# A change to a kernel

A Trainium2 kernel in raw Bass for eight cores. Each change is traced through the code before it is run; then its result is given, and at the end why.

## The inputs

From the reference program:

~~~python
kernel_name = 'mk_adaln_d1_jaxref_1024_29e85e'
def setup_inputs(seed: int = 0):
    np.random.seed(seed)
    _w = jnp.asarray
    def _L0_attn_setup():
        import jax, jax.numpy as jnp
        import numpy as np
        B, S, D_IN, D_H = (8, 2048, 1024, 1024)
        LR = 0.01
        key = jax.random.key(seed)
        ks = jax.random.split(key, 6)
        return {'in_seq': jax.random.normal(ks[0], (B, S, D_IN), jnp.float32), 'theta_K': jax.random.normal(ks[1], (D_H, D_IN), jnp.float32) * 0.02, 'theta_V': jax.random.normal(ks[2], (D_H, D_IN), jnp.float32) * 0.02, 'theta_Q': jax.random.normal(ks[3], (D_H, D_IN), jnp.float32) * 0.02, 'W0': jax.random.normal(ks[4], (D_H, D_H), jnp.float32) * 0.02, 'b0': jnp.zeros((D_H,), jnp.float32)}
    _L0_attn_in = _L0_attn_setup()
    def _L0_ffn_setup():
        import jax, jax.numpy as jnp
        import numpy as np
        TOP_K = 2
        key = jax.random.key(seed)
        ks = jax.random.split(key, 8)
        B, S, H, F, E = (1, 1024, 1024, 1024, 8)
        Fs = 2 * F
        s = lambda k, shape, scale: jax.random.normal(k, shape, dtype=jnp.float32) * scale
        return {'x': s(ks[0], (B, S, H), 1.0), 'router_w': s(ks[1], (H, E), 0.02), 'gate_w': s(ks[2], (E, H, F), 0.02), 'up_w': s(ks[3], (E, H, F), 0.02), 'down_w': s(ks[4], (E, F, H), 0.02), 'shared_gate_w': s(ks[5], (H, Fs), 0.02), 'shared_up_w': s(ks[6], (H, Fs), 0.02), 'shared_down_w': s(ks[7], (Fs, H), 0.02)}
    _L0_ffn_in = _L0_ffn_setup()
    _L0_c = _w((lambda *s: np.random.randn(*s).astype(np.float32) * 0.05)(4, 1024))
    _L0_wmod = _w((lambda *s: np.random.randn(*s).astype(np.float32) * 0.05)(1024, 6 * 1024) * (1024 ** -0.5))
    _d = {
        "L0_attn_in_seq": _L0_attn_in["in_seq"],
        "L0_attn_theta_K": _L0_attn_in["theta_K"],
        "L0_attn_theta_V": _L0_attn_in["theta_V"],
        "L0_attn_theta_Q": _L0_attn_in["theta_Q"],
        "L0_attn_W0": _L0_attn_in["W0"],
        "L0_attn_b0": _L0_attn_in["b0"],
        "L0_ffn_router_w": _L0_ffn_in["router_w"],
        "L0_ffn_gate_w": _L0_ffn_in["gate_w"],
        "L0_ffn_up_w": _L0_ffn_in["up_w"],
        "L0_ffn_down_w": _L0_ffn_in["down_w"],
        "L0_ffn_shared_gate_w": _L0_ffn_in["shared_gate_w"],
        "L0_ffn_shared_up_w": _L0_ffn_in["shared_up_w"],
        "L0_ffn_shared_down_w": _L0_ffn_in["shared_down_w"],
        "L0_c": _L0_c,
        "L0_wmod": _L0_wmod,
    }
    _x0 = _d["L0_attn_in_seq"]
    _d["L0_attn_in_seq"] = jax.random.normal(jax.random.fold_in(jax.random.key(seed), 1), (4, 4096, 1024), dtype=_x0.dtype)
    del _x0
    return _d
~~~

## The kernel

This version passes the check below. Parts that the changes do not touch are left out, as marked.

~~~python
import numpy as np
import ml_dtypes
from contextlib import ExitStack
import concourse.bass as bass
import concourse.mybir as mybir
from concourse.bass_utils import run_bass_kernel_spmd
F32 = mybir.dt.float32
BF16 = mybir.dt.bfloat16
U32 = mybir.dt.uint32
AF = mybir.ActivationFunctionType
ALU = mybir.AluOpType
AX = mybir.AxisListType
P = 128
D = 1024
DT = 8
LR = 0.01
EPS = 1e-5
STEP = 2 * LR / D
# ... lines 19 to 26 left out
def ap(t, offset, dims):
    return bass.AP(t, offset, dims)
class Chain:
    def __init__(self, eng, sem):
        self.eng, self.sem, self.n = eng, sem, 0
    def then(self, ins):
        ins.then_inc(self.sem, 1)
        self.n += 1
    def wait(self):
        self.eng.wait_ge(self.sem, self.n)
# ... lines 37 to 42 left out
def build_schedule(NPRE, NG):
    NS, NBK = NG // 2, (NG + 3) // 4
# ... lines 45 to 51 left out
    def norm_of(g):
        return [("ln", g), ("xn", g), ("x", g)]
    def update(s, dt):
        return [("u", s, dt), ("wa", s, dt), ("wc", s, dt)]
    out += [("gr", 0), ("kt", 0, 0), ("n", 0, 0), ("gr", 1), ("n", 0, 1), ("kt", 0, 1), ("n", 0, 2), ("vrow",)]
    if own(0):
        out += [("n", 0, 3), ("kt", 1, 0), ("n", 0, 4), ("kt", 1, 1), ("v", 0, 0, 0), ("n", 0, 5), ("v", 0, 0, 1)]
        out += [("n", 0, 6), ("v", 0, 0, 2), ("n", 1, 0), ("v", 0, 0, 3), ("n", 1, 1), ("qcol",)]
# ... lines 60 to 80 stand in the diff
        grad, fill = [[] for _ in range(2)], [[] for _ in range(DT)]
        def norm(g, i):
            (grad[1] if i < 2 else fill[i - 2]).append(("ln", g))
            fill[i - 1].append(("xn", g))
            fill[i].append(("x", g))
# ... lines 86 to 122 left out
        for i in range(8):
            if not own(0) and 1 <= s < 5 and i == 6:
                fill[i] += [("zero", s - 1)]
            if own(0) and s == 6:
                fill[i] += [("r5", i)]
            if own(0) and s == 7 and i < 4:
                fill[i] += [("r5", 8 + 2 * i), ("r5", 9 + 2 * i)]
        if own(0) and s == 7:
            fill[6] += [("bc", 5, 0)]
            fill[7] += [("bc", 5, 1)]
        if NPRE and s == 3:
            fill[5] += [("qcol",)]
# ... lines 135 to 157 stand in the diff
        elif own(s):
            if first:
                out += [("qg", s)]
            out += [("kw1", s, 0), ("g", s, 0), ("kw1", s, 1), ("sc", s), ("qw", s, 0), ("o", s, 0)] + grad[0]
            out += [("g", s, 1), ("qw", s, 1), ("o", s, 1)] + grad[1]
        else:
            out += [("kw1", s, 0), ("g", s, 0), ("kw1", s, 1), ("sc", s)]
            out += [("v", s + 1, 0, 0)] + grad[0] + [("g", s, 1), ("v", s + 1, 0, 1)] + grad[1]
        if last:
            break
        for dt in range(DT):
# ... lines 169 to 179 left out
            out += fill[dt]
# ... lines 181 to 184 left out
        out += [("kw", s + 1, et) for et in range(DT - 2, DT)]
    g = NG - 2
    out += [("l2a", g + 1), ("l2b", g), ("gu", 0), ("er", NS - 2), ("gu", 1), ("l2c", g), ("l2b", g + 1), ("gu", 2),
# ... lines 188 to 195 stand in the diff
        if step[2] < DT - 1:
            return []
        return ["p_rhs", "p_rhs", "e_rhs0", "e_rhs1"]
    if kind == "n":
        return ["p_n", "v_nB"] + (["a_nT"] if step[2] < 6 else [])
    return {
        "ln": ["v_var", "a_rstd"], "xn": ["v_xn"], "x": ["p_x", "a_x"], "k": ["p_k", "a_k"], "q": ["p_q", "a_q"],
        "gr": ["p_gr", "v_gr"], "qg": ["p_qg", "v_qg"],
        "kt": ["p_kt", "a_kt"], "sc": ["p_rhs", "p_rhs", "e_rhs0", "e_rhs1"], "g": ["p_g", "p_g", "e_G0", "e_G1"],
# ... lines 205 to 211 left out
def count_signals(sched):
    total, at = {}, {}
    for step in sched:
# ... lines 215 to 221 left out
def place_banks(SCHED, AT):
    bank, before, held = {}, {}, [[], []]
    n = 0
    for step in SCHED:
        kind = step[0]
        if kind in FREED_BY:
# ... lines 228 to 248 left out
        self.total, self.at = count_signals(self.sched)
        self.bank, self.before = place_banks(self.sched, self.at)
ROLES = (Role(0, SPLIT // P, 640), Role(SPLIT // P, (SEQ - SPLIT) // P, 512))
def build_program():
# ... lines 253 to 256 left out
    d_wmod = nc.dram_tensor("wmod", [D, 6 * D], F32, kind="ExternalInput")
# ... lines 258 to 269 left out
    d_zero = nc.dram_tensor("zero", [P, D], BF16, kind="ExternalInput")
# ... lines 271 to 281 left out
    with ExitStack() as octx:
        E = octx.enter_context
        def sem(name):
            return E(nc.semaphore(name))
        S = {name: sem(name) for name in sorted(set(ROLES[0].total) | set(ROLES[1].total))}
        ld_role = sem("ld_role")
        ld_const, ld_vb = sem("ld_const"), sem("ld_vb")
        ld_wm = [sem(f"ld_wm{i}") for i in range(MODS)]
        ld_row = [sem(f"ld_row{i}") for i in range(4)]
        ld_thV, ld_Qrw = (sem(n) for n in ("ld_thV", "ld_Qrw"))
        ld_w0, ld_thK = ([sem(f"ld_{n}{i}") for i in range(2)] for n in ("w0", "thK"))
        ld_x, ld_xp = [sem("ld_x0"), sem("ld_x1")], [sem(f"ld_xp{i}") for i in range(1, 4)]
        ld_xe = [sem("ld_xe0"), sem("ld_xe1")]
        st_x2, st_h2 = [sem("st_x2_0"), sem("st_x2_1")], [sem("st_h2_0"), sem("st_h2_1")]
        st_gb = sem("st_gb")
        ld_h2T = [sem(f"ld_h2T{i}") for i in range(3)]
        st_hx = [sem(f"st_hx{i}") for i in range(3)]
        ld_g = [sem("ld_g0"), sem("ld_g1")]
        ld_u = [sem("ld_u0"), sem("ld_u1")]
        ld_d = [sem("ld_d0"), sem("ld_d1")]
        ld_hx = sem("ld_hx")
        ld_x2 = [sem(f"ld_x2_{i}") for i in range(RING)]
        st_ring = [sem(f"st_ring{i}") for i in range(RING)]
        ld_yg = [sem(f"ld_yg{i}") for i in range(6)]
        ld_z = [sem(f"ld_z{i}") for i in range((OWN_MAX + 3) // 4)]
        st_out = sem("st_out")
        p_xT, p_g2, p_u2, p_y = (sem("p_" + n) for n in ("xT", "gate", "up", "y"))
        a_own, a_c, a_init, a_W0, a_xT, a_g2 = (sem("a_" + n) for n in ("own", "c", "init", "W0", "xT", "gate"))
# ... lines 310 to 316 stand in the diff
            return E(nc.sbuf_tensor(name, shape, dt))
        s_ident = T("s_ident", [P, P], BF16)
        s_role = T("s_role", [1, 1], U32)
# ... lines 320 to 337 left out
        with ExitStack() as xctx:
            xb = xctx.enter_context(nc.sbuf_tensor("xb", [P, D], F32))
        h2x = T("h2x", [P, 2 * D], BF16)
        with ExitStack() as actx:
            def TA(name, shape, dt):
                return actx.enter_context(nc.sbuf_tensor(name, shape, dt))
            thK = TA("s_thK", [P, DT * D], BF16)
            thQ = TA("s_thQ", [P, DT * D], BF16)
            hft, Kft, rowstg = [None, None], [None, None], [None, None]
            for y in range(2):
                with ExitStack() as rctx:
                    rowstg[y] = rctx.enter_context(nc.sbuf_tensor(f"rowstg{y}", [P, 2 * 2 * D], F32))
# ... lines 350 to 367 left out
            tmpo = TA("tmpo", [P, D], F32)
# ... lines 369 to 372 left out
            ga_bc = TA("ga_bc", [P, D], F32)
            cb_bc = TA("cb_bc", [P, D], F32)
            sb_bc = TA("sb_bc", [P, D], F32)
# ... lines 376 to 388 left out
            with ExitStack() as rctx:
                rowstg2 = rctx.enter_context(nc.sbuf_tensor("rowstg2", [P, 2 * D], F32))
# ... lines 391 to 398 left out
            xn = TA("xn", [P, D], BF16)
            silc = TA("silc", [P, DT], F32)
# ... lines 401 to 405 left out
        with ExitStack() as bctx:
            def TB(name, shape, dt):
                return bctx.enter_context(nc.sbuf_tensor(name, shape, dt))
            w0g = TB("w0g", [P, DT * D], BF16)
# ... lines 410 to 425 left out
        with ExitStack() as zctx:
            zb0 = zctx.enter_context(nc.sbuf_tensor("zb0", [P, 8 * D], F32))
            zctx.enter_context(nc.sbuf_tensor("under_z", [P, 4 * DT * D], BF16))
            zb1 = zctx.enter_context(nc.sbuf_tensor("zb1", [P, 4 * D], F32))
        def x_rows(g):
# ... lines 431 to 442 stand in the diff
            NS, NBK, NSEG = NG // 2, (NG + 3) // 4, NE * REG
            SCHED, TOTAL, AT, BANK, BEFORE = r.sched, r.total, r.at, r.bank, r.before
            h2hi, w1g = pair[NBK % 2], pair[1 - NBK % 2]
            wG, wU, wD = (w0g, w1g), (w0u, w1u), (w0d, w1d)
            def own(s):
                return 2 * s >= NPRE
            def after(eng, name, *step):
                eng.wait_ge(S[name], AT[name, step])
# ... lines 451 to 511 left out
            def last_block(i, jh):
                return ap(rowstg[0], 2 * D * i + 128 + jh * D, [[4 * D, P], [256, 4], [1, 128]])
            def row_sums(row):
                return {2: ga_bc, 3: sb_bc, 4: cb_bc, 5: tmpo}[row]
            def row_half(row, jh):
                if row == 5 and not NPRE:
                    return last_block(1, jh)
# ... lines 519 to 529 stand in the diff
                for step in SCHED:
                    kind, arg = step[0], step[1:]
                    if step in (("kw", 0, DT - 1), ("es", NPRE // 2)):
                        {"kw": lambda: t.wait_ge(ld_vb, 64), "es": lambda: t.wait_ge(a_init, 2)}[kind]()
                    if kind == "x":
                        b = At[BANK[step, 0]]
                        after(t, "v_xn", "xn", arg[0])
# ... lines 537 to 540 left out
                    elif kind == "colc":
                        b = A[BANK[step, 0]]
                        t.wait_ge(v_mod, DT)
# ... lines 544 to 547 left out
                        m.then_inc(S["p_col"], 1)
                    elif kind == "cols":
                        b = A[BANK[step, 0]]
                        t.wait_ge(v_mod, 2 * DT)
# ... lines 552 to 555 left out
                        m.then_inc(S["p_col"], 1)
# ... lines 557 to 580 left out
                        m.then_inc(S["p_qc"], 1)
                    elif kind == "bc":
                        row, jh = arg
# ... lines 584 to 593 stand in the diff
                    elif kind == "k0":
                        for dt in range(DT):
                            t.wait_ge(S["v_thK"], dt + 1)
                            if dt == 0:
                                after(t, "a_x", "x", 3)
                            for et in K0_ENDS:
                                m = t.matmul(K0[et][:, 0:512], thK[:, dt * D + et * P:dt * D + (et + 1) * P],
                                             hft[0][:, dt * 512:(dt + 1) * 512], start=(dt == 0), stop=(dt == DT - 1))
                                if dt == DT - 1:
                                    m.then_inc(S["p_k"], 1)
# ... lines 604 to 821 left out
            def gate_up(t, k, fj):
                kind, i, u = BLK[k][0], BLK[k][1], UNIT[k]
                n = DT * k + fj
                if fj == 0:
                    if FIRST[u] == k:
                        t.wait_ge(ld_g[u % 2], 16 * (u // 2 + 1))
# ... lines 828 to 925 left out
            def scalar_prog(s_, own_, flag_reg):
                for step in SCHED:
                    kind, arg = step[0], step[1:]
                    if kind == "ln":
                        after(s_, "v_var", "ln", arg[0])
                        own_.then(s_.activation(lnt[:, 14:15], lnt[:, 13:14], AF.Ln, bias=EPS))
                        own_.wait()
                        s_.activation(lnt[:, 15:16], lnt[:, 14:15], AF.Exp, scale=-0.5).then_inc(S["a_rstd"], 1)
# ... lines 934 to 945 stand in the diff
                    elif kind == "zero":
                        i = arg[0]
                        s_.dma_start(ap(d_hx, 2 * i * CAP * D, [[ZR * D, CAP // ZR], [CAP * D, 2], [1, ZR * D]]),
                                     ap(d_zero, 0, [[0, CAP // ZR], [0, 2], [1, ZR * D]])).then_inc(ld_const, 16)
                    elif kind == "vrow":
                        for jh in range(2):
# ... lines 952 to 963 stand in the diff
                            s_.wait_ge(ld_w0[dt // 4], 16)
                        s_.copy(Wbf[:, dt * D:(dt + 1) * D], WT[:, dt * D:(dt + 1) * D]).then_inc(a_W0, 1)
                    elif kind == "k" or kind == "q":
# ... lines 967 to 974 stand in the diff
                        o = et * 512 + lo
                        if step == ("k", 0, 6):
                            s_.wait_ge(S["v_kc"], 1)
                        s_.activation(dst[:, o:o + n], A[BANK[step, 0]][:, 0:n], AF.Identity,
                                      bias=bias[:, et:et + 1]).then_inc(S["a_" + kind], 1)
                    elif kind == "k0e":
                        for et in K0_ENDS[0::2]:
                            s_.activation(Kft[0][:, et * 512:(et + 1) * 512], K0[et][:, 0:512], AF.Identity,
# ... lines 983 to 997 left out
                    elif kind == "g":
                        s, cc = arg
                        for jh in range(2 if own(s) else 1):
                            s_.wait_ge(S["p_g"], AT["p_g", step] - 1 + jh)
                            o = cc * D + jh * 512
                            s_.activation(Gsb[:, o:o + 512], U[jh][:, 0:512], AF.Identity,
                                          scale=-STEP).then_inc(S[f"e_G{jh}"], 1)
# ... lines 1005 to 1011 left out
                    elif kind == "l2a":
# ... lines 1013 to 1015 left out
                        own_.wait()
                        s_.activation(l[:, 15:16], l[:, 14:15], AF.Exp, scale=-0.5).then_inc(S["a_rstd2"], 1)
# ... lines 1018 to 1085 left out
            def vector_prog(v, own_, flag_reg):
                def moments(x, l, done):
                    v.bn_stats(l[:, 0:6], x[:, 0:512])
                    own_.then(v.bn_stats(l[:, 6:12], x[:, 512:1024]))
                    own_.wait()
                    v.bn_aggr(l[:, 12:14], l[:, 0:12]).then_inc(done, 1)
                for step in SCHED:
                    kind, arg = step[0], step[1:]
                    if kind == "ln":
# ... lines 1095 to 1100 stand in the diff
                        moments(t_[:, o:o + D], lnt, S["v_var"])
                    elif kind == "xn":
                        g = arg[0]
# ... lines 1104 to 1106 left out
                        t_, o = x_place(g, NPRE)
                        v.tensor_scalar(xn[:, :], t_[:, o:o + D], lnt[:, 12:13], lnt[:, 15:16],
                                        op0=ALU.subtract, op1=ALU.mult).then_inc(S["v_xn"], 1)
                    elif kind == "mc" or kind == "ms":
                        dt, a_ = arg[0], cb_bc if kind == "mc" else sb_bc
                        n = dt if kind == "mc" else DT + dt
                        if n == 0:
                            v.wait_ge(a_c, 1)
                        v.wait_ge(ld_wm[n % MODS], 16 * (n // MODS + 1))
                        w = wmb[:, (n % MODS) * D:(n % MODS + 1) * D]
                        if dt == 0:
                            v.tensor_scalar_mul(a_[:, :], w, silc[:, 0:1]).then_inc(v_mod, 1)
                        else:
# ... lines 1120 to 1142 stand in the diff
                        row, dt = arg
                        n, acc = MOD_ROWS.index(arg), row_sums(row)
                        v.wait_ge(ld_row[n % 2], 16 * (n // 2 + 1))
                        w = x2b[:, (n % 2) * D:(n % 2 + 1) * D]
                        if dt == 0:
                            v.tensor_scalar_mul(acc[:, :], w, silc[:, 0:1]).then_inc(v_mod, 1)
                        else:
                            v.wait_ge(v_mod, 2 * DT + MOD_ROWS.index((row, dt - 1)) + 1)
                            v.scalar_tensor_tensor(acc[:, :], w, silc[:, dt:dt + 1], acc[:, :],
                                                   op0=ALU.mult, op1=ALU.add).then_inc(v_mod, 1)
                    elif kind == "colc":
# ... lines 1154 to 1158 left out
                        own_.wait()
# ... lines 1160 to 1170 left out
                    elif kind == "k0e":
                        v.wait_ge(S["v_kc"], 1)
                        for et in K0_ENDS[1::2]:
                            v.wait_ge(S["p_k"], K0_ENDS.index(et) + 1)
# ... lines 1175 to 1190 left out
                    elif kind == "bc":
# ... lines 1192 to 1200 left out
                        if not NPRE and row == 2 and jh == 1:
                            after(v, "v_bc", *step)
                            own_.then(v.tensor_scalar(tmpo[:, :], dst[:, :], 0.0, 0.5, op0=ALU.is_ge, op1=ALU.subtract))
                            own_.wait()
                            own_.then(v.scalar_tensor_tensor(dst[:, :], dst[:, :], 4.0, tmpo[:, :],
                                                             op0=ALU.mult, op1=ALU.mult))
                            own_.wait()
                            v.scalar_tensor_tensor(dst[:, :], dst[:, :], 0.5, tmpo[:, :],
                                                   op0=ALU.max, op1=ALU.mult).then_inc(bounded, 1)
                    elif kind == "gr":
# ... lines 1211 to 1222 left out
                        own_.wait()
# ... lines 1224 to 1274 left out
                    elif kind == "o":
# ... lines 1276 to 1294 left out
                        v.tensor_add(x2, x2, tmpo[:, :]).then_inc(S["v_x2"], 1)
# ... lines 1296 to 1311 left out
                    elif kind == "l2c":
# ... lines 1313 to 1318 left out
                        own_.wait()
                        v.scalar_tensor_tensor(h2m[:, (c16 % 3) * D:(c16 % 3 + 1) * D], tmpo[:, :],
                                               lnt2[:, g % 2 * 16 + 15:g % 2 * 16 + 16], sb_bc[:, :], op0=ALU.mult, op1=ALU.add).then_inc(S["v_h2"], 1)
                    elif kind == "er":
# ... lines 1323 to 1326 left out
                        own_.wait()
# ... lines 1328 to 1331 left out
                        own_.wait()
# ... lines 1333 to 1341 left out
                        own_.wait()
# ... lines 1343 to 1345 left out
                        own_.wait()
# ... lines 1347 to 1351 left out
                        own_.wait()
                        own_.then(v.reciprocal(rcol[:, 4:6], rcol[:, 2:4]))
                        own_.wait()
                        w0 = 2 * (2 * s - NPRE)
# ... lines 1356 to 1358 left out
                    elif kind == "es":
# ... lines 1360 to 1364 left out
                        own_.wait()
# ... lines 1366 to 1368 left out
                        own_.wait()
                        own_.then(v.tensor_tensor(ov3, ov3, ap(s_slot, NE, [[3 * NE, P], [0, 2], [1, NE]]), op=ALU.mult))
                        own_.wait()
                        own_.then(v.tensor_add(slotab[:, :], slotab[:, :], over[:, :]))
                        own_.wait()
# ... lines 1374 to 1376 left out
                        own_.wait()
                        own_.then(v.reduce_sum(slf[:, :], ap(mk4, 0, [[4 * NE, P], [NE, 4], [1, NE]]), axis=AX.X))
                        own_.wait()
                        w0 = 2 * (2 * s - NPRE)
                        v.tensor_copy(sl2[:, w0:w0 + 4], slf[:, :]).then_inc(S["v_slot"], 1)
# ... lines 1382 to 1385 left out
                own_.wait()
                own_.then(v.reduce_max(flagf[:, NE:NE + 1], flagf[:, 0:NE], axis=AX.X))
                own_.wait()
# ... lines 1389 to 1401 left out
            def vector_moe(v, own_, flag_reg):
# ... lines 1403 to 1437 left out
                def add_routed(c16):
                    z, o = zslot(c16)
                    v.wait_ge(ld_z[c16 // 4], 16)
                    for k2 in range(2):
                        landed, n, rows = y_place(c16, k2)
                        v.wait_ge(landed, 16 * n)
                        if k2 or c16 < 4:
                            own_.wait()
# ... lines 1446 to 1487 left out
            def gpsimd_prog(g, own_, flag_reg):
                def first_state():
                    for i in range(2):
                        g.dma_start(WT[:, 4 * i * D:4 * (i + 1) * D],
                                    ap(d_w0T, 4 * i * P * D, [[D, P], [P * D, 4], [1, D]])).then_inc(ld_w0[i], 16)
# ... lines 1493 to 1495 left out
                g.wait_ge(v_mod, 2)
# ... lines 1497 to 1499 left out
                g.wait_ge(v_mod, DT + 3)
                w_cast(g, thV, d_thV, ld_thV)
                if NPRE:
                    first_state()
                    g.wait_ge(ld_thV, 16)
                    g.wait_ge(ld_w0[1], 16)
# ... lines 1506 to 1510 left out
                if NPRE:
                    for i, (row, q) in enumerate(((2, ga_bc), (5, tmpo))):
# ... lines 1513 to 1517 left out
                        own_.then(g.tensor_scalar_min(t1, q[:, :], -0.25))
                        own_.wait()
                        g.tensor_sub(t0, t0, t1)
                        own_.then(g.tensor_single_scalar(q[:, :], q[:, :], 0.0, op=ALU.is_ge))
                        own_.wait()
                        own_.then(g.tensor_mul(q[:, :], q[:, :], t0))
                        own_.wait()
# ... lines 1525 to 1530 stand in the diff
                    for jh in range(2):
                        q = last_block(0, jh)
                        g.tensor_scalar_max(t0, q, 0.25)
                        own_.then(g.tensor_scalar_min(t1, q, -0.25))
                        own_.wait()
                        g.tensor_sub(t0, t0, t1)
                        own_.then(g.tensor_single_scalar(q, q, 0.0, op=ALU.is_ge))
                        own_.wait()
                        own_.then(g.tensor_mul(q, q, t0))
                        own_.wait()
                        own_.then(g.tensor_add(q, q, t1))
                        own_.wait()
                    g.dma_start(ap(d_gb, 0, [[D, P], [128, DT], [1, 128]]),
                                ap(rowstg[0], 128, [[4 * D, P], [256, DT], [1, 128]])).then_inc(st_gb, 16)
                def w_matrix(u, dst, which, done):
                    if u in (0, NE + 1):
                        half = 0 if u == 0 else 1
                        t, row, first = ((d_sgw, 2 * D, half * D), (d_suw, 2 * D, half * D),
                                         (d_sdw, D, half * D * D))[which]
                    else:
                        t, row, first = (d_gw, d_uw, d_dw)[which], D, (u - 1) * D * D
# ... lines 1552 to 1572 stand in the diff
                        after(g, "p_rhs", *step)
                        w_matrix(0, w0d, 2, ld_d[0])
                    if step[0] != "es":
# ... lines 1576 to 1607 left out
                def gather_rows(rows):
                    for i in range(RING):
                        g.wait_ge(st_ring[i], 16 * ring_uses(i))
                    for n, c16 in enumerate(Z_ORDER):
                        for k2 in range(2):
                            if n >= NY // 2:
                                g.wait_ge(v_z, n - NY // 2 + 1)
                            landed, _, place = y_place(c16, k2)
# ... lines 1616 to 1618 left out
                            ).then_inc(landed, 16)
                g.wait_ge(p_y, Y0[S1])
                with g.If_ne(flag_reg, 0):
                    beyond()
                    gather_rows(NSEG)
                with g.If_eq(flag_reg, 0):
# ... lines 1625 to 1645 stand in the diff
                    if n >= 2:
                        sy.wait_ge(v_mod, 2 * DT + n - 1)
                    row, dt = MOD_ROWS[n]
                    sy.dma_start(x2b[:, (n % 2) * D:(n % 2 + 1) * D],
# ... lines 1650 to 1678 stand in the diff
                            load_last(0)
                            load_last(1)
                        if arg[0] + 2 < 2 * DT:
                            load_last(arg[0] + 2)
                    elif kind == "mr":
                        if MOD_ROWS.index(arg) + 2 < len(MOD_ROWS):
                            load_mod_row(MOD_ROWS.index(arg) + 2)
# ... lines 1686 to 1689 left out
                    elif kind == "xe":
                        if NPRE:
                            sy.wait_ge(bounded, 2)
                        else:
                            sy.wait_ge(v_mod, 2 * DT + 6)
                        for g in (NPRE, NPRE + 1):
                            sy.dma_start(x2b[:, (g % 2) * D:(g % 2 + 1) * D], x_rows(g)).then_inc(ld_xe[g % 2], 16)
# ... lines 1697 to 1701 left out
                    elif kind == "l2c" and arg[0] + 2 < NG:
# ... lines 1703 to 1705 left out
                        sy.dma_start(x2b[:, (g % 2) * D:(g % 2 + 1) * D], x_rows(g)).then_inc(ld_xe[g % 2], 16)
# ... lines 1707 to 1808 left out
        def scalar_prog(s_):
            flag_reg = s_.alloc_register("beyond_act")
            s_.dma_start(s_ident[:, :], d_ident[:, :]).then_inc(ld_const, 16)
            s_.dma_start(xb[:, :], x_rows(0)).then_inc(ld_x[0], 16)
            s_.dma_start(b_f32[:, :], ap(d_b0, 0, [[512, 2], [1, 512]])).then_inc(ld_vb, 16)
            for g in range(1, 4):
                t_, o = x_place(g)
                s_.dma_start(t_[:, o:o + D], x_rows(g)).then_inc(ld_xp[g - 1], 16)
# ... lines 1817 to 1821 left out
            s_.activation(silc[:, :], silc[:, :], AF.Silu).then_inc(a_c, 1)
# ... lines 1823 to 1845 left out
        def load_mod(sy, n):
            if n >= MODS:
                sy.wait_ge(v_mod, n - MODS + 1)
# ... lines 1849 to 1852 left out
            sy.dma_start(wmb[:, o:o + D],
                         ap(d_wmod, (n % DT) * P * 6 * D + row * D, [[6 * D, P], [1, D]])).then_inc(ld_wm[n % MODS], 16)
# ... lines 1855 to 1926 left out
~~~

## The check

Each version is built for the chip and then run in the instruction-level simulator with its race detector on. The run must end, and the outputs must be finite and agree with the reference within bounds. A version can fail by a data race, a semaphore race, a deadlock, NaN or inf, wrong values, a read of memory that it has not written, or a refusal by the build. The simulator fills memory that was never written with NaN and refuses most reads of bytes that still belong to an earlier tile.

## Change 1, to the kernel above

~~~diff
--- before.py
+++ after.py
@@ -60,21 +60,23 @@
         out += [("qs", dt) for dt in range(DT)] + [("n", 1, 2)]
         for et in range(DT):
             out += ([("n", 1, et + 3)] if et < 4 else []) + [("q", 0, et)]
-        out += [("v", 0, 1, i) for i in range(4)] + [("qg", 0), ("qg", 1)]
+            if 2 <= et < 6:
+                out += norm_of(et + 2)
+            elif et >= 6:
+                out += [("row", et - 6)]
+        out += [("v", 0, 1, i) for i in range(4)] + [("row", 2), ("row", 3), ("qg", 0), ("qg", 1)]
     else:
         out += [("n", 0, 3), ("v", 0, 0, 0), ("n", 0, 4), ("v", 0, 0, 1), ("n", 0, 5), ("v", 0, 0, 2), ("n", 0, 6)]
         out += [("v", 0, 0, 3)] + [("v", 0, 1, i) for i in range(4)]
     out += [("w0", dt) for dt in range(DT)] + [("kw", 0, et) for et in range(DT)]
     if own(0):
-        out += [("kw1", 0, 0), ("g", 0, 0), ("kw1", 0, 1), ("row", 0), ("row", 1), ("sc", 0), ("row", 2), ("qw", 0, 0)]
-        out += [("g", 0, 1), ("row", 3), ("qw", 0, 1)] + update(0, 0) + [("row", 4)] + update(0, 1) + [("row", 5), ("xe",)]
-        out += update(0, 2) + [("row", 6), ("b", 0)] + update(0, 3) + [("row", 7), ("bc", 2, 0), ("bc", 2, 1), ("o", 0, 0)]
-        out += update(0, 4) + [("row", 8), ("o", 0, 1)] + update(0, 5) + [("row", 9), ("row", 10)]
-        out += update(0, 6) + [("row", 11)] + update(0, 7) + norm_of(4) + [("row", 12)]
-        out += [("v", 1, 0, 0), ("kw", 1, 0), ("kw", 1, 1)] + norm_of(5) + [("row", 13), ("v", 1, 0, 1), ("kw", 1, 2)]
-        out += [("kw", 1, 3), ("row", 14)] + norm_of(6) + [("v", 1, 0, 2), ("kw", 1, 4), ("row", 15), ("v", 1, 0, 3)]
-        out += norm_of(7) + [("kw", 1, 5), ("row", 16)] + [("v", 1, 1, i) for i in range(4)] + [("row", 17)]
-        out += [("kw", 1, 6), ("kw", 1, 7), ("row", 18)] + [("zero", i) for i in range(4)]
+        out += [("kw1", 0, 0), ("g", 0, 0), ("kw1", 0, 1), ("row", 4), ("row", 5), ("xe",), ("sc", 0), ("qw", 0, 0)]
+        out += [("row", 6), ("row", 7), ("g", 0, 1), ("qw", 0, 1), ("bc", 2, 0), ("bc", 2, 1)] + update(0, 0) + [("o", 0, 0)]
+        out += update(0, 1) + [("row", 16), ("v", 1, 0, 0), ("o", 0, 1)] + update(0, 2) + [("row", 17), ("v", 1, 0, 1)]
+        out += [("kw", 1, 0), ("b", 0)] + update(0, 3) + [("zero", 0), ("row", 18), ("v", 1, 0, 2), ("kw", 1, 1)]
+        out += update(0, 4) + [("row", 19), ("v", 1, 0, 3), ("kw", 1, 2)] + update(0, 5) + [("row", 20), ("v", 1, 1, 0)]
+        out += [("kw", 1, 3)] + update(0, 6) + [("row", 21), ("v", 1, 1, 1), ("kw", 1, 4)] + update(0, 7) + [("zero", 1)]
+        out += [("row", 22), ("v", 1, 1, 2), ("kw", 1, 5), ("v", 1, 1, 3), ("row", 23), ("kw", 1, 6), ("kw", 1, 7)]
     for s in range(1 if own(0) else 0, NS):
         j, first = s // 2, s % 2 == 0
         last = s == NS - 1
@@ -135,23 +137,20 @@
         if NPRE and s in (4, 5):
             for i in range(4):
                 fill[(1, 2, 5, 7)[i] if first else (1, 2, 4, 7)[i]] += [("qs", 4 * (s - 4) + i)]
-        if NPRE and s in (2, 4, 6):
-            row = {2: 4, 4: 3, 6: 2}[s]
+        if NPRE and s in (0, 2, 4, 6):
+            row = {0: 4, 2: 3, 4: 2, 6: 5}[s]
             for dt in range(DT):
                 (grad[1] if dt < 2 else fill[dt - 1]).append(("mr", row, dt))
-        if NPRE and s in (3, 5, 7):
-            for i in range(3 if s < 7 else 2):
-                fill[(2, 4, 6)[i]] += [("mr", 5, 3 * (s // 2 - 1) + i)]
-        for row, at, dt in ((4, 3, 3), (3, 5, 3), (2, 7, 5), (5, 8, 0)):
+        for row, at, dt in ((4, 2, 5), (3, 4, 5), (2, 6, 5), (5, 8, 0)):
             if NPRE and s == at:
                 fill[dt] += [("bc", row, 0)]
                 fill[dt + 1] += [("bc", row, 1)]
         if NPRE and s == NPRE // 2 - 1:
             fill[6] += [("xe",)]
         if own(s) and s == 1:
-            out += [("kw1", 1, 0), ("g", 1, 0), ("row", 19), ("kw1", 1, 1), ("sc", 1), ("row", 20), ("qw", 1, 0)]
-            out += [("row", 21)] + [("k", 1, et) for et in range(4)] + [("row", 22)] + [("k", 1, et) for et in range(4, DT)]
-            out += [("row", 23), ("g", 1, 1), ("qw", 1, 1)] + [("bc", row, jh) for row in (4, 3) for jh in range(2)]
+            out += [("kw1", 1, 0), ("g", 1, 0), ("kw1", 1, 1), ("sc", 1), ("qw", 1, 0)] + [("k", 1, et) for et in range(4)]
+            out += [("zero", 2)] + [("k", 1, et) for et in range(4, DT)] + [("zero", 3), ("g", 1, 1), ("qw", 1, 1)]
+            out += [("bc", row, jh) for row in (3, 4) for jh in range(2)]
             for g in range(2):
                 out += [("l2a", g), ("l2b", g), ("l2c", g)]
             out += [("o", 1, 0)] + grad[0] + [("o", 1, 1)] + grad[1]
@@ -188,8 +187,7 @@
             ("es", NS - 2), ("ht", g), ("gu", 3), ("l2c", g + 1), ("gu", 4), ("ht", g + 1), ("gu", 5), ("er", NS - 1),
             ("gu", 6), ("es", NS - 1), ("gu", 7)]
     return out
-MOD_ROWS = ([(4, dt) for dt in range(DT)] + [(5, dt) for dt in range(3)] + [(3, dt) for dt in range(DT)] +
-            [(5, dt) for dt in range(3, 6)] + [(2, dt) for dt in range(DT)] + [(5, dt) for dt in range(6, DT)])
+MOD_ROWS = [(row, dt) for row in (4, 3, 2, 5) for dt in range(DT)]
 def signals(step):
     kind = step[0]
     if kind == "kw":
@@ -310,7 +308,7 @@
         v_own, v_mod, v_flag, v_act, v_y, v_x3, v_z, v_out = (sem("v_" + n) for n in (
             "own", "mod", "flag", "act", "y", "x3", "z", "out"))
         g_set, g_own, g_row, bounded = sem("g_set"), sem("g_own"), sem("g_row"), sem("bounded")
-        a_row = sem("a_row")
+        ld_sum = sem("ld_sum")
         (o_w, o_hx, o_g, o_sg, o_u, o_act, o_y, o_ye, o_st) = (sem("o_" + n) for n in (
             "w", "hx", "g", "sg", "u", "act", "y", "ye", "st"))
         def T(name, shape, dt):
@@ -431,12 +429,16 @@
             return ap(d_x, g * P * D, [[D, P], [1, D]])
         def x_slot(g, NPRE):
             return 1 if NPRE and g % 2 and 4 <= g < NPRE + 6 else 0
+        def beside(g, NPRE):
+            return not NPRE and 5 <= g < 8
         def x_place(g, NPRE=0):
             if 1 <= g < 4:
                 return ((x2b, 0), (x2b, D), (tmpo, 0))[g - 1]
+            if beside(g, NPRE):
+                return ((cb_bc, 0), (sb_bc, 0), (tmpo, 0))[g - 5]
             return ((xb, 0), (rowstg2, D))[x_slot(g, NPRE)]
         def x_count(g, NPRE):
-            return sum(x_slot(i, NPRE) == x_slot(g, NPRE) for i in (0, *range(4, g + 1)) if i <= g)
+            return sum(x_slot(i, NPRE) == x_slot(g, NPRE) for i in (0, *range(4, g + 1)) if i <= g and not beside(i, NPRE))
         def programs(r):
             NPRE, NCH, CAP = r.npre, r.nch, r.cap
             NG, REG, OVB, HC, TEW = NPRE + NCH, NCH * P, NE * CAP, CAP // 2, CAP // P
@@ -519,11 +521,9 @@
                 return row_sums(row)[:, jh * 512:(jh + 1) * 512]
             def row_stage(n):
                 t, i = (x2b, rowstg2)[n % 4 // 2], n % 2
-                if 8 <= n < 12:
-                    t, i = rowstg[1], n - 8
-                elif 12 <= n < 18:
-                    t, i = ((rowstg2, 0), (rowstg2, 1), (rowstg[1], 3))[n % 3]
-                elif n >= 18:
+                if n >= 16:
+                    t, i = rowstg[1], 2 + n % 2
+                elif n >= 8:
                     t = rowstg2
                 return t[:, i * D:(i + 1) * D]
             def tensor_prog(t, flag_reg):
@@ -584,10 +584,10 @@
                         b = A[BANK[step, 0]]
                         if NPRE:
                             t.wait_ge(v_mod, 2 * DT + MOD_ROWS.index((row, DT - 1)) + 1)
-                        elif row in (2, 5):
-                            t.wait_ge(v_mod, 3 * DT if row == 2 else 5 * DT)
+                        elif row == 4:
+                            t.wait_ge(g_row, DT)
                         else:
-                            t.wait_ge(g_row, DT if row == 4 else 2 * DT)
+                            t.wait_ge(v_mod, {2: 3, 3: 4, 5: 6}[row] * DT)
                         free_bank(t, step)
                         t.matmul(b[:, 0:512], ones_f[:, :], row_half(row, jh),
                                  start=True, stop=True).then_inc(S["p_bc"], 1)
@@ -934,12 +934,8 @@
                     elif kind == "x":
                         g = arg[0]
                         after(s_, "p_x", "x", g)
-                        if g == 4 and not NPRE:
-                            s_.wait_ge(g_row, 2)
                         s_.copy(ap(hft[(g // 4) % 2], (g % 4) * P, [[DT * 512, P], [512, DT], [1, P]]),
                                 ap(At[BANK[step, 0]], 0, [[1024, P], [P, DT], [1, P]])).then_inc(S["a_x"], 1)
-                        if 4 <= g < 8 and not NPRE:
-                            s_.dma_start(xb[:, :], x_rows(g + 1)).then_inc(ld_x[0], 16)
                     elif kind == "cols":
                         s_.wait_ge(ld_const, 16 * 5)
                         s_.copy(absoffs[0:1, :], s_ebase[0:1, :]).then_inc(a_init, 1)
@@ -952,12 +948,6 @@
                             s_.wait_ge(S["p_vr"], jh + 1)
                             s_.activation(h2m[0:1, jh * 512:(jh + 1) * 512], A[BANK[step, jh]][0:1, 0:512],
                                           AF.Identity, scale=-1.0).then_inc(S["a_vr"], 1)
-                    elif kind == "row" and arg[0] >= DT:
-                        n = arg[0]
-                        dt, acc = n % DT, (cb_bc, sb_bc)[n // DT - 1]
-                        s_.wait_ge(ld_row[n % 4], 16 * (n // 4 + 1))
-                        s_.activation(acc[:, :] if dt == 0 else row_stage(n), row_stage(n), AF.Identity,
-                                      scale=silc[:, dt:dt + 1]).then_inc(a_row, 1)
                     elif kind == "w0":
                         dt = arg[0]
                         if dt % 4 == 0:
@@ -967,8 +957,8 @@
                         j, et = arg
                         dst, bias = (Kft[j % 2], kb) if kind == "k" else (Qft, qb)
                         lo, n = block_cols(j, kind)
-                        if kind == "k" and j == 1 and not NPRE and et % 4 == 0:
-                            s_.wait_ge(g_row, 10 if et else 3)
+                        if kind == "k" and (j, et) == (1, 0) and not NPRE:
+                            s_.wait_ge(v_mod, 4 * DT)
                         if kind == "q" and (j, et) == (NPRE // 4, 0):
                             s_.wait_ge(S["v_qc"], 1)
                         after(s_, "p_" + kind, *step)
@@ -1095,6 +1085,8 @@
                         g = arg[0]
                         if 1 <= g < 4:
                             v.wait_ge(ld_xp[g - 1], 16)
+                        elif beside(g, NPRE):
+                            v.wait_ge(ld_xp[g - 5], 32)
                         else:
                             v.wait_ge(ld_x[x_slot(g, NPRE)], 16 * x_count(g, NPRE))
                         t_, o = x_place(g, NPRE)
@@ -1120,23 +1112,24 @@
                             v.wait_ge(v_mod, n)
                             v.scalar_tensor_tensor(a_[:, :], w, silc[:, dt:dt + 1], a_[:, :],
                                                    op0=ALU.mult, op1=ALU.add).then_inc(v_mod, 1)
-                    elif kind == "row" and arg[0] < DT:
-                        dt = arg[0]
-                        v.wait_ge(ld_row[dt % 4], 16 * (dt // 4 + 1))
+                    elif kind == "row":
+                        n, dt = arg[0], arg[0] % DT
+                        acc = sb_bc if n >= 16 else ga_bc
+                        v.wait_ge(*((ld_row[2 + n % 2], 16 * (n // 2 - 5)) if n >= 16 else (ld_row[n % 4], 16 * (n // 4 + 1))))
                         if dt == 0:
-                            v.tensor_scalar_mul(ga_bc[:, :], row_stage(dt), silc[:, 0:1]).then_inc(v_mod, 1)
+                            v.tensor_scalar_mul(acc[:, :], row_stage(n), silc[:, 0:1]).then_inc(v_mod, 1)
                         else:
-                            v.wait_ge(v_mod, 2 * DT + dt)
-                            v.scalar_tensor_tensor(ga_bc[:, :], row_stage(dt), silc[:, dt:dt + 1], ga_bc[:, :],
+                            v.wait_ge(v_mod, (3 * DT if n >= 16 else 2 * DT) + dt)
+                            v.scalar_tensor_tensor(acc[:, :], row_stage(n), silc[:, dt:dt + 1], acc[:, :],
                                                    op0=ALU.mult, op1=ALU.add).then_inc(v_mod, 1)
                     elif kind == "r5":
                         i, (dt, jh) = arg[0], divmod(arg[0], 2)
-                        v.wait_ge(ld_row[jh], 16 * (7 + dt))
+                        v.wait_ge(ld_row[jh], 16 * (3 + dt))
                         stage, acc = last_block(0, jh), last_block(1, jh)
                         if dt == 0:
                             v.tensor_scalar_mul(acc, stage, silc[:, 0:1]).then_inc(v_mod, 1)
                         else:
-                            v.wait_ge(v_mod, 3 * DT + i - 1)
+                            v.wait_ge(v_mod, 4 * DT + i - 1)
                             v.scalar_tensor_tensor(acc, stage, silc[:, dt:dt + 1], acc,
                                                    op0=ALU.mult, op1=ALU.add).then_inc(v_mod, 1)
                     elif kind == "mr":
@@ -1525,6 +1518,26 @@
                         g.tensor_add(q[:, :], q[:, :], t1).then_inc(bounded, 1)
                     g.wait_ge(bounded, 2)
                     g.dma_start(d_gb[:, :], row_sums(5)[:, :]).then_inc(st_gb, 16)
+                def load_sum(n):
+                    g.dma_start(row_stage(n), ap(d_wmod, (n - DT) * P * 6 * D + 4 * D, [[6 * D, P], [1, D]])).then_inc(ld_sum, 16)
+                if not NPRE:
+                    g.wait_ge(a_c, 1)
+                    g.wait_ge(v_mod, 3 * DT)
+                    after(g, "v_xn", "xn", 5)
+                    load_sum(DT)
+                    for n in range(DT, 2 * DT):
+                        w, dt = row_stage(n), n - DT
+                        g.wait_ge(ld_sum, 16 * (dt + 1))
+                        if dt:
+                            g.wait_ge(g_row, dt)
+                        if n + 1 < 2 * DT:
+                            load_sum(n + 1)
+                        if dt == 0:
+                            g.tensor_scalar_mul(cb_bc[:, :], w, silc[:, 0:1]).then_inc(g_row, 1)
+                        else:
+                            own_.then(g.tensor_scalar_mul(w, w, silc[:, dt:dt + 1]))
+                            own_.wait()
+                            g.tensor_add(cb_bc[:, :], cb_bc[:, :], w).then_inc(g_row, 1)
                 def bound_last():
                     after(g, "v_bc", "bc", 5, 1)
                     t0, t1 = last_block(1, 0), last_block(1, 1)
@@ -1552,21 +1565,12 @@
                     g.dma_start(ap(dst, 0, [[DT * D, P], [D, DT], [1, D]]),
                                 ap(t, first, [[row, P], [P * row, DT], [1, D]])).then_inc(done, 16)
                 for step in SCHED:
-                    if step[0] == "row" and step[1] >= DT:
-                        n = step[1]
-                        acc = (cb_bc, sb_bc)[n // DT - 1]
-                        g.wait_ge(a_row, n - DT + 1)
-                        if n > DT:
-                            g.wait_ge(g_row, n - DT)
-                        if n % DT:
-                            g.tensor_add(acc[:, :], acc[:, :], row_stage(n)).then_inc(g_row, 1)
-                        else:
-                            g.sem_inc(g_row, 1)
                     if not NPRE and step == ("bc", 5, 1):
                         bound_last()
+                    if step == ("k", NBK - 1, DT - 1):
+                        after(g, "p_k", *step)
+                        w_matrix(0, w0g, 0, ld_g[0])
                     if step == ("q", NBK - 1, DT - 1):
-                        after(g, "p_k", "k", NBK - 1, DT - 1)
-                        w_matrix(0, w0g, 0, ld_g[0])
                         after(g, "p_q", *step)
                         w_matrix(0, w0u, 1, ld_u[0])
                     if step == ("sc", NS - 1):
@@ -1625,21 +1629,19 @@
                     gather_rows(OVB)
             def sync_prog(sy, flag_reg):
                 def load_row(n):
-                    if n >= 14:
-                        sy.wait_ge(g_row, n - (9 if n >= 20 else 10))
-                    elif n >= 12:
-                        sy.wait_ge(v_mod, 3 * DT)
-                        sy.wait_ge(g_row, n - 11)
-                    elif n >= 4:
+                    if n >= 18:
+                        sy.wait_ge(v_mod, 3 * DT + n - 17)
+                    elif 4 <= n < 8:
                         sy.wait_ge(v_mod, 2 * DT + n - 3)
                     elif n == 0:
                         sy.wait_ge(ld_vb, 64)
+                    landed = ld_row[2 + n % 2] if n >= 16 else ld_row[n % 4]
                     sy.dma_start(row_stage(n), ap(d_wmod, (n % DT) * P * 6 * D + (2, 4, 3)[n // DT] * D,
-                                                  [[6 * D, P], [1, D]])).then_inc(ld_row[n % 4], 16)
+                                                  [[6 * D, P], [1, D]])).then_inc(landed, 16)
                 def load_last(i):
                     dt, jh = divmod(i, 2)
                     if i >= 2:
-                        sy.wait_ge(v_mod, 3 * DT + i - 1)
+                        sy.wait_ge(v_mod, 4 * DT + i - 1)
                     sy.dma_start(last_block(0, jh), ap(d_wmod, dt * P * 6 * D + 5 * D + jh * 512,
                                                        [[6 * D, P], [128, 4], [1, 128]])).then_inc(ld_row[jh], 16)
                 def load_mod_row(n):
@@ -1650,29 +1652,38 @@
                                  ap(d_wmod, dt * P * 6 * D + row * D, [[6 * D, P], [1, D]])).then_inc(ld_row[n % 2], 16)
                 for step in SCHED:
                     kind, arg = step[0], step[1:]
-                    if NPRE and step == ("u", 1, 4):
+                    if NPRE and step == ("w0", 0):
+                        sy.wait_ge(ld_w0[1], 16)
                         load_mod_row(0)
                         load_mod_row(1)
                     if (kind == "xn" and arg[0] > 3) or kind == "vrow":
                         last = arg[0] if arg else 3
                         after(sy, "v_xn", "xn", last)
                         for g in range(4, NG):
-                            before = [i for i in range(4, g) if x_slot(i, NPRE) == x_slot(g, NPRE)]
-                            if last == (before[-1] if before else 3) and (NPRE or not 5 <= g < 9):
-                                t_, o = x_place(g, NPRE)
+                            before = [i for i in range(4, g) if x_slot(i, NPRE) == x_slot(g, NPRE) and not beside(i, NPRE)]
+                            t_, o = x_place(g, NPRE)
+                            if beside(g, NPRE):
+                                if last == 3:
+                                    sy.wait_ge(S["p_col"], 2)
+                                    sy.dma_start(t_[:, o:o + D], x_rows(g)).then_inc(ld_xp[g - 5], 16)
+                            elif last == (before[-1] if before else 3):
                                 sy.dma_start(t_[:, o:o + D], x_rows(g)).then_inc(ld_x[x_slot(g, NPRE)], 16)
                     elif kind == "mc":
                         load_mod(sy, arg[0] + MODS)
                     elif kind == "ms" and DT + arg[0] + MODS < 2 * DT:
                         load_mod(sy, DT + arg[0] + MODS)
-                    elif kind == "w0" and arg[0] == 0:
-                        if not NPRE:
-                            sy.wait_ge(ld_w0[0], 16)
-                            for n in range(4):
-                                load_row(n)
+                    elif step == ("qcol",) and not NPRE:
+                        sy.wait_ge(ld_w0[0], 16)
+                        for n in range(4):
+                            load_row(n)
                     elif kind == "row":
-                        if arg[0] + 4 < 3 * DT:
-                            load_row(arg[0] + 4)
+                        n = arg[0]
+                        if n < 4:
+                            load_row(n + 4)
+                        elif n < 6:
+                            load_row(n + 12)
+                        elif 16 <= n < 22:
+                            load_row(n + 2)
                     elif kind == "r5":
                         if arg[0] == 0:
                             after(sy, "p_o", "o", 6, 0)
~~~

### Trace

1. The hunks, in diff order.
   - Schedule, role 0 (`NPRE` = 0): norms of groups 4 to 7 and rows 0 to 3 move before `w0`. Rows 4 to 7 and 16 to 23 are spread after `w0`, and rows 8 to 15 leave the schedule.
   - Loop over `s`: `mr` and `bc` move for the role with `NPRE`; `s == 1` loses its rows.
   - `MOD_ROWS`: plain order 4, 3, 2, 5.
   - Semaphores: `a_row` goes, `ld_sum` comes.
   - `beside`, `x_place`, `x_count`: groups 5, 6, 7 land in `cb_bc`, `sb_bc`, `tmpo`.
   - `row_stage`: n >= 16 uses `rowstg[1]` slots 2 and 3; 8 to 15 use `rowstg2`.
   - Tensor `bc`: new `v_mod` counts, and row 3 waits on `v_mod` in place of `g_row`.
   - Scalar: two `g_row` waits, the `xb` loads and the `row` branch go; `k` (1,0) waits on `v_mod`.
   - Vector: `ln` waits on `ld_xp`; `row` covers 16 to 23; `r5` counts change.
   - GpSimd: a new block sums row 4 into `cb_bc`; the old row adds go; `w0g` loads at `k`.
   - Sync: `load_row` gates, semaphores and issue points change; `beside` loads are added; `load_mod_row` starts at `w0`.

2. `v_mod` totals in role 0. `mc` and `ms` give 16, rows 0 to 7 give 24, rows 16 to 23 give 32, and sixteen `r5` steps give 48.
   - The tensor waits are `{2: 3, 3: 4, 5: 6}[row] * DT` = 24, 32, 48, which match.
   - `r5` step i waits `4 * DT + i - 1`, so i = 2 waits 33, reached after step 0, and i = 15 waits 46. These match too.

3. `MOD_ROWS` for the other role has 32 entries, eight per row. `bc` waits `2 * DT + MOD_ROWS.index((row, DT - 1)) + 1`: 24 for row 4, 32 for row 3, 40 for row 2, 48 for row 5. The `mr` steps run at s = 0, 2, 4, 6 in the same order 4, 3, 2, 5, so each wait names the last add of its row.

4. Groups 5 to 7 beside `xb`. Could their loads overwrite live bytes?
   - Sync first does `after(sy, "v_xn", "xn", 3)`, so group 3 in `tmpo` has been read. It then waits `p_col` >= 2, after the column matmuls that use `cb_bc` and `sb_bc`.
   - `ld_xp[g - 5]` goes from 16 to 32. Vector passed its `ld_xp[g - 1], 16` waits before `xn` 3, so the second increment comes after the first wait has been met.
   - `x_count` gives 2 for g = 4 and 3 for g = 8. The load of 8 is issued at `xn` 4, after `v_xn` 4. The `xb` chain is ordered.

5. The GpSimd sum. Its first load goes to `rowstg2` slot 0, last read by row 6, and `g.wait_ge(v_mod, 3 * DT)` covers that read. `cb_bc` was read by `xn` 5, and `after(g, "v_xn", "xn", 5)` closes that.
   - dt = 0: wait `ld_sum` 16, issue row 9 to slot 1, multiply into `cb_bc`, `g_row` = 1.
   - dt = 1: wait 32, wait `g_row` 1, then issue row 10 to slot 0, whose reader has just finished.
   - dt = 7: wait 128, no further load.
   Only one load is outstanding at each `ld_sum` wait, because n + 1 is issued after n has landed. The in-place multiply is followed by `own_.wait()` before the add. All operands lie in SBUF, which GpSimd may use.

6. `sb_bc` and `rowstg[1]`. Row 16 writes `sb_bc` on vector, after `xn` 6 on the same engine in the schedule. The removed scalar wait at `x` 4 guarded `rowstg[1]` slots 0 and 1, which rows no longer use. Slots 2 and 3 are the part that the old `k` waits protected; `s_.wait_ge(v_mod, 4 * DT)` at `k` (1,0) now covers all eight row reads. What else shares `rowstg2` or `rowstg[1]` early is in lines left out.

7. The row loads in `x2b` and `rowstg2`. `load_row(4)` to `load_row(7)` wait `2 * DT + n - 3`: 17, 18, 19, 20, that is, rows 0 to 3 consumed. `xe` waits 22, so rows 4 and 5 are out of `x2b` before groups 0 and 1 land there. Buffer reuse is closed.

8. The semaphores of those loads: can one count be met by another row's load? The line is `landed = ld_row[2 + n % 2] if n >= 16 else ld_row[n % 4]`.
   - `ld_row[2]` carries rows 2, 6, 16, 18, 20, 22. `ld_row[3]` carries 3, 7, 17, 19, 21, 23.
   - Vector waits for row 6 at `ld_row[2]` >= 16 * (6 // 4 + 1) = 32, and for row 16 at 16 * (8 - 5) = 48. As totals these are right.

9. The issue order on sync, at the schedule's row steps: step 2 issues `load_row(6)` after `v_mod` 19, and step 3 issues `load_row(7)` after `v_mod` 20. Step 4 takes `elif n < 6: load_row(n + 12)`, which is `load_row(16)`; step 5 is `load_row(17)`.
   - In `load_row`, n = 16 fails `n >= 18`, fails `4 <= n < 8` and fails `n == 0`. It therefore waits for nothing, and 17 likewise.
   - `xe`, with its wait for 22, comes only after row 5, and 22 precedes row 6 as well.

10. Is anything else ordering load 16 after row 6's wait? Row 6's arrival is recorded only in `ld_row[2]`, and vector's wait for it stands at step 6, later than steps 4 and 5. The printed gate before load 16 is `v_mod` 20, meaning row 3 done. Vector can still be at row 4 with loads 6 and 16 both in flight.
    - `ld_row[2]` stands at 16 after row 2, and 16 more from either load, or a mixture, reaches 32. The Trainium skill's page on DMA states that two in-flight DMAs sharing one semaphore can satisfy the earlier wait early, and that completion is not FIFO per issuing engine. Using the one sync queue does not close this.
    - `ld_row[3]` has the same fault with rows 7 and 17.
    - The old code gated each such load: `load_row(8)` waited 21, row 4's read.

11. The later pairs are sound: `load_row(18)` waits `3 * DT + 1` = 25, row 16 consumed, and 22 waits 29, row 20 consumed. `r5` on `ld_row[0]` starts at 48 after rows 0 and 4 gave 32; the first `load_last` is issued at `r5` step 0, long after both were read.

12. Weighing. Space is hardly changed, the counts agree, and no wait cycle shows in the printed lines. The fault that stands is the ungated `load_row(16)` and `load_row(17)` on semaphores whose waits for rows 6 and 7 are still open. The missing order is in the program whatever the timing, so a race detector should report a semaphore wait that different increments can meet. A stale row 6 would be the data consequence, met at the same wait. The forecast is a semaphore race on `ld_row[2]` or `ld_row[3]`.

Verdict before the run: it fails with a semaphore race (chance of passing: 10 in 100).

### Result

The version failed with a semaphore race.

~~~text
SemaphoreRace: DVE (I-32930) waits for semaphore $171 ld_row2 >= 32, which can be met by SP (I-46385) (incremented it to 32) and also by SP (I-46388) (incremented it to 48): on hardware the wait may pass after either.
~~~

## Trying a fix

Step 10 found this: DVE's row 6 wait, ld_row2 >= 32, meets row 6's increment to 32 and the ungated row 16's to 48. Rows 7 and 17 share the slip. Loads 16 and 17 must follow the landing of 6 and 7; a wait on that same count supplies it.

~~~diff
--- before.py
+++ after.py
@@ -1632,4 +1632,6 @@
                     if n >= 18:
                         sy.wait_ge(v_mod, 3 * DT + n - 17)
+                    elif n >= 16:
+                        sy.wait_ge(ld_row[2 + n % 2], 32)
                     elif 4 <= n < 8:
                         sy.wait_ge(v_mod, 2 * DT + n - 3)
~~~

Sync issues loads 6 and 7 at steps 2 and 3, so its waits for 32 need nothing issued later and close no cycle. The third increments then follow the increments that the vector waits counted, which makes them safe. No space or total changes. The remaining risk is a second fault hidden so far: an early load into rowstg2 or rowstg[1] over memory used by left-out lines, or the moved sums. Chance of passing: 77 in 100.

The patched version passed the check.

The pass confirms that the loads of rows 16 and 17 no longer race with the waits for rows 6 and 7; it was not run on a chip. The patch cures the fault. It gives up having loads 6 and 16, or 7 and 17, in flight together. Separate semaphores for rows 16 and up would keep that overlap, if any are free. The two halves of the patched gate were not tested apart.

## Why change 1 failed

A load on a shared semaphore is safe for an earlier wait when its increment is ordered after that wait, or after the increments which that wait counted. In `load_row`, n = 16 and n = 17 met no branch, so neither order existed. Before the change the third load on `ld_row[2]` was `load_row(10)`, and the branch for n >= 4 held it for `v_mod` 23, which means row 6 consumed.

A chip could be harmed too: the Trainium skill's DMA page says two in-flight DMAs sharing a semaphore can pass the earlier wait before its data has landed.

The trace in hindsight. The forecast was right, and by the right cause. Steps 8 to 10 decided it, and they hold.

The result settles the doubt on `ld_row[2]`. The same fault on `ld_row[3]` with rows 7 and 17, named in step 10, was not reported; the patched version orders it by the same lines. Step 6 left open what else shares `rowstg2` and `rowstg[1]`; the pass of the patched version settles that for the simulator only.

To carry over. When loads are moved to another existing semaphore or issued earlier, list every load on that semaphore in issue order. For each wait on it, check that every increment which the wait does not count is ordered after that wait, or after the increments which the wait counts. For that wait, loads that it counts together need no order among themselves; another wait that counts only some of them still asks for one.
